# A change to a kernel

A Trainium2 kernel in raw Bass. Each change is traced through the code before it is run; then its result is given, and at the end why.

## The inputs

From the reference program:

~~~python
kernel_name = 'mk_macaron_d1_jaxref_r8_b4f904'
~~~

The reference program's inputs, by name, type and shape:

~~~text
L0_attn_u: float32 [8, 512, 128]
L0_attn_WA: float32 [128, 128]
L0_attn_WB: float32 [128, 128]
L0_attn_WAf: float32 [128, 128]
L0_attn_WBf: float32 [128, 128]
L0_attn_w1: float32 [1, 128]
L0_attn_w2: float32 [1, 128]
L0_attn_b: float32 [1]
L0_attn_Wc: float32 [1, 128]
L0_ffn_centroids: float32 [64, 128]
L0_ffn_expert_biases: float32 [64]
L0_ffn_Ws_up: float32 [128, 64]
L0_ffn_Ws_down: float32 [64, 128]
L0_ffn_W_up: float32 [64, 128, 64]
L0_ffn_W_down: float32 [64, 64, 128]
~~~

## The kernel

This version passes the check below. Parts that the changes do not touch are left out, as marked.

~~~python
from contextlib import ExitStack
import concourse.bass as bass
from concourse import mybir
B, T, D = 8, 512, 128
E, F, TOPK = 64, 64, 8
P = 128
NB = T // P
R = P // E
NJ = F // R
NT = NJ + 1
RING = 5
SLOTS = -(-NT // RING) * RING
LAG = RING + 1
GRING = LAG + 1
ORING = 4
NLOW = (NT // 2 + 1, NT // 2)
AW = D + 2
AS = 256
NPIECE = 4
JP = NJ // NPIECE
NSPLIT = 8
JS = NJ // NSPLIT
VW = 3
LN_EPS = 1e-5
SUM_EPS = 2 * 1e-8
WARM_START, WARM_ROWS = 11, 1
TAKEN = -3.0e38
class Phase:
    def __init__(self, p, q, at, prep=None, norm0=None, mid=None, norm2=None, keep=None, post=None, first=False, use=None):
        self.p, self.q, self.at, self.first, self.late = p, q, at, first, at.get("late")
        self.late_act = at.get("late_act", self.late)
        self.cw_dma = prep is not None and "cw_pack" in at
        self.use = p // 2 if isinstance(p, int) else use
        self.steady_a, self.steady_b = prep is not None and post is not None, prep is not None and mid is not None and norm2 is None
        self.prep, self.norm0, self.mid, self.norm2, self.keep, self.post = prep, norm0, mid, norm2, keep, post
NORM0 = ("stat0", "aggr0", "rstd0", "norm0")
AT_FIRST = {
    "x_t": 15, "x_copy": 15, "x_split": 29, "aff": 18, "sig": 21, "bias": 19, "max": 21, "take": 21,
    "gate": 21, "sum": 21, "inv": 28, "cw_t": 33, "cw_copy": 33,
    "stat0": (7, 8), "aggr0": 8, "rstd0": 9, "shift0": 10, "norm0_act": 11,
    "v": 11, "v_copy": 14, "wu_hi": (None, None, None, 4, 8, 12, 16, 20),
    "wu_lo": (None, None, None, 7, 11, 15, 19, 23), "wd_hi": (None, 3, 6, 10, 14, 18, 22, 24),
# ... lines 43 to 45 left out
AT_SECOND = {
    "x_t": 27, "x_copy": 27, "x_split": 28, "aff": 29, "sig": 30, "bias": 29, "max": 30, "take": 30,
    "gate": 30, "sum": 30, "inv": 34,
    "y_t": 5, "x1": 6, "stat1": (7, 7), "aggr1": 8, "rstd1": 8, "norm1": (9, 10), "xu": 11, "u_t": 14,
    "u_copy": 14, "attn": 17, "tanh": 18, "gamma": 16, "x2": (19, 19),
    "stat2": (20, 21), "aggr2": 21, "rstd2": 22, "norm2": (23, 23),
    "y": 2, "mix": 2,
    "stat0": (11, 12), "aggr0": 13, "rstd0": 13, "norm0": (15, 16),
    "keep": 26,
}
AT_THIRD = {
    "x_t": 4, "x_copy": 4, "x_split": 5, "aff": 7, "sig": 9, "bias": 8, "max": 9, "take": 9,
    "gate": 9, "sum": 9, "inv": 15, "cw_pack": (15, 17), "cw_copy": 23,
    "y_t": 6, "x1": 8, "stat1": (10, 12), "aggr1": 13, "rstd1": 14, "norm1": (16, 18), "xu": 19, "u_t": 22,
    "u_copy": 22, "attn": 25, "tanh": 25, "gamma": 25, "x2": (27, 28),
    "stat2": (29, 30), "aggr2": 30, "rstd2": 31, "norm2": (33, 34),
    "late": 3,
}
AT_STEADY_A = {
    "x_t": 6, "x_copy": 6, "x_split": 9, "aff": 10, "sig": 13, "bias": 11, "max": 13, "take": 13,
    "gate": 13, "sum": 13, "inv": 21, "cw_pack": (21, 23), "cw_copy": 29,
    "y_t": 6,
    "stat0": (20, 22), "aggr0": 24, "rstd0": 25, "norm0": (28, 30),
    "y": 2, "out": 8, "keep": 11,
}
AT_STEADY_B = {
    "x_t": 1, "x_copy": 1, "x_split": 3, "aff": 6, "sig": 8, "bias": 7, "max": 8, "take": 8,
    "gate": 8, "sum": 8, "inv": 15, "cw_pack": (15, 17), "cw_copy": 23,
    "y_t": 6, "x1": 8, "stat1": (10, 12), "aggr1": 13, "rstd1": 14, "norm1": (16, 18), "xu": 19, "u_t": 22,
    "u_copy": 22, "attn": 25, "tanh": 25, "gamma": 25, "x2": (27, 28),
    "stat2": (29, 30), "aggr2": 30, "rstd2": 31, "norm2": (33, 34),
    "y": 2,
}
AT_MID_PREP = {
    "x_t": 27, "x_copy": 27, "x_split": 28, "aff": 29, "sig": 30, "bias": 29, "max": 30, "take": 30,
    "gate": 30, "sum": 30, "inv": 34,
# ... lines 82 to 86 left out
AT_LAST = {
# ... lines 88 to 90 left out
def over_phases(eng, phase):
    phase(Phase(0, 0, AT_FIRST, prep=(0, 0, 1), norm0=1, first=True))
    phase(Phase(1, 1, AT_SECOND, mid=0, norm2=0, prep=(1, 2, 0), keep=0, norm0=2))
    phase(Phase(2, 0, AT_THIRD, prep=(1, 0, 2), mid=1))
    with eng.Fori(2, B - 1) as c:
        phase(Phase(2 * c - 1, 1, AT_STEADY_A, norm2=c - 1, post=c - 2, prep=(c, 2, c - 1), keep=c - 1, norm0=c + 1, use=c - 1))
        phase(Phase(2 * c, 0, AT_STEADY_B, prep=(c, 0, c + 1), mid=c, use=c))
    c = B - 1
    at = {k: v for k, v in AT_STEADY_A.items() if k not in NORM0}
    phase(Phase(2 * c - 1, 1, at, norm2=c - 1, post=c - 2, prep=(c, 2, c - 1), keep=c - 1))
    phase(Phase(2 * c, 0, AT_MID_PREP, mid=c, norm2=c, prep=(c, 2, c)))
    phase(Phase(2 * c + 1, 1, AT_LAST, post=c - 1, keep=c))
def build(nc, x, route_dram, shared_dram, mix_dram, w_up, w_down, out):
    fp32, fp32r = mybir.dt.float32, mybir.dt.float32r
    ALU, ACT, AX = mybir.AluOpType, mybir.ActivationFunctionType, mybir.AxisListType
    ctx = ExitStack()
    with ctx:
        def sb(name, shape, dt=fp32, align=32):
            return ctx.enter_context(nc.sbuf_tensor(name, shape, dt, align_bytes=align))
        def sem(name):
            return ctx.enter_context(nc.semaphore(name))
        ROW, TILE = 512 * 4, P * 4
# ... lines 113 to 118 left out
        x_raw = sb("x_raw", [P, T], fp32, ROW)
        cw = [sb(f"cw{q}", [P, T], fp32, ROW) for q in range(2)]
# ... lines 121 to 123 left out
        x1, x2, x2_kept = (sb(n, [P, NB, D], fp32, ROW) for n in ("x1", "x2", "x2_kept"))
        out_sb = sb("out_sb", [P, NB, D], fp32, ROW)
        normed = [sb(f"normed{k}", [P, NB, D], fp32, ROW) for k in range(3)]
        xu = sb("xu", [P, NB, D], fp32, ROW)
        y_sb = sb("y_sb", [P, T], fp32, ROW)
        SU, SD, SW = 0, P, 2 * P
        A1, A2 = 2 * P, 2 * P + AW
        I1, I2 = A2 + AW, A2 + 2 * AW
        BC = I2 + AW
# ... lines 133 to 135 left out
        e0, e1 = sb("e0", [P, P], fp32, TILE), sb("e1", [P, P], fp32, TILE)
        zeros_r = sb("zeros_r", [P, P], fp32r, TILE)
        mix = sb("mix", [P, BC + 2], fp32, TILE)
        u_mid = sb("u_mid", [P, T + 2], fp32, TILE)
# ... lines 140 to 148 left out
        th, gamma = sb("th", [P, NB]), sb("gamma", [P, NB])
        sig, biased, taken = sb("sig", [P, NB, E]), sb("biased", [P, NB, E]), sb("taken", [P, NB, E])
        top = sb("top", [P, NB, TOPK])
        w_sel, w_dup = sb("w_sel", [P, NB, E + 1]), sb("w_dup", [P, NB, E, R], fp32, TILE)
        w_sum, w_inv = sb("w_sum", [P, NB]), sb("w_inv", [P, NB])
        u16 = mybir.dt.uint16
        w_norm = sb("w_norm", [P, NB, E])
        w_halves, cw_halves = sb("w_halves", [P, NB, 2, P], u16, TILE), sb("cw_halves", [P, NB, 2, P], u16, TILE)
        shift = sb("shift", [P, NB])
        up = [ctx.enter_context(nc.psum_tensor(f"up{i}", [P, T], fp32)) for i in range(RING)]
        y_ps = ctx.enter_context(nc.psum_tensor("y_ps", [P, T], fp32))
        side = ctx.enter_context(nc.psum_tensor("side", [P, 2 * T], fp32))
        side0, side1 = side[:, 0:T], side[:, T:2 * T]
        att = side[:, :].rearrange("p (n c) -> p n c", c=AS)
        aff = side1.rearrange("p (n d) -> p n d", n=NB)[:, :, 0:E]
# ... lines 164 to 181 left out
        norm_done = [sem(f"norm_done{k}") for k in range(3)]
        def pair(name):
            return [sem(f"{name}{q}") for q in range(2)]
        x_turned, x_copied, x_hi_done, x_lo_done = pair("x_turned"), pair("x_copied"), pair("x_hi_done"), pair("x_lo_done")
        aff_done, half_tanh_done = pair("aff_done"), pair("half_tanh_done")
        sig_done, bias_done, top_done, taken_done = pair("sig_done"), pair("bias_done"), pair("top_done"), pair("taken_done")
        sel_done, sum_done, inv_done = pair("sel_done"), pair("sum_done"), pair("inv_done")
        first_dup_done = sem("first_dup_done")
        dup_done, cw_turned, cw_done = pair("dup_done"), pair("cw_turned"), pair("cw_done")
        x1_done, xu_done, u_turned, u_copied = (sem(s) for s in ("x1_done", "xu_done", "u_turned", "u_copied"))
        att_done, tanh_done, gamma_done, mix_done = (sem(s) for s in ("att_done", "tanh_done", "gamma_done", "mix_done"))
        x2_done, kept_done, out_done = sem("x2_done"), sem("kept_done"), sem("out_done")
        w_packed, cw_moved = sem("w_packed"), sem("cw_moved")
        held, power_set, shift_done = sem("held"), sem("power_set"), sem("shift_done")
        norm_from = [x_in, x1, x2]
        norm_from_done = [None, x1_done, x2_done]
        def before(t):
            return (0, t) if t >= 0 else (1, t + SLOTS)
        def low_count(ph, t):
            back, t = before(t)
            return NLOW[t % 2] * (ph.p - back) + t // 2 + 1
        def halves(ph, name, t):
            at = ph.at.get(name, ())
            blocks = [n for h, a in enumerate(at) if a == t for n in range(h * NB // 2, (h + 1) * NB // 2)]
            return blocks, bool(blocks) and blocks[-1] == NB - 1
        def half(h, n):
            return slice(h * n // 2, (h + 1) * n // 2)
        def hold(eng, s, value):
            eng.wait_ge(s, value)
            if not isinstance(value, int):
                eng.sem_inc(held, 1)
        def rows(ap, n):
            return ap[:, n * P:(n + 1) * P]
        def halves_of(ap, n):
            return ap.bitcast(u16).rearrange("p (n c h) -> p n h c", n=n, h=2)
        spread_operands = (w_dup[:, :, :, :], w_sel[:, :, 0:E].unsqueeze(3).to_broadcast([P, NB, E, R]),
                           w_inv[:, :].unsqueeze(2).unsqueeze(3).to_broadcast([P, NB, E, R]))
        block = ctx.enter_context(nc.Block())
        @block.sync
        def _(sp):
            def rows_of(dram, c):
                return dram[bass.ds(c, 1), :, :].rearrange("o (n p) d -> p (o n) d", p=P)
            def load_x(c, wait=True):
                if wait:
                    sp.wait_ge(norm_done[0], c)
                sp.dma_start(x_in[:, :, :], rows_of(x, c)).then_inc(x_in_done, 16)
            def load_res(c, wait=True):
                if wait:
                    sp.wait_ge(x1_done, c)
                sp.dma_start(x_res[:, :, :], rows_of(x, c)).then_inc(x_res_done, 16)
            def store(c):
                sp.wait_ge(out_done, c + 1)
                sp.dma_start(rows_of(out, c), out_sb[:, :, :]).then_inc(out_stored, 16)
            def load_pieces(i):
                js = slice(i * JP, (i + 1) * JP)
                sp.dma_start(wu_raw[:, js, :], w_up[:, js, :]).then_inc(wu_in[i], 16)
                sp.dma_start(wd_raw[:, js, :], w_down[:, js, :]).then_inc(wd_in[i], 16)
            def turn_weights(p):
                hold(sp, w_packed, p - 1)
                sp.dma_start(cw_halves[:, :, :, :].rearrange("p n h c -> p (n h) c"), w_halves[:, :, :, :].rearrange("p n h c -> p (n h c)"),
                             transpose=True).then_inc(cw_moved, 16)
            load_x(0, wait=False)
            sp.dma_start(route[:, :], route_dram).then_inc(route_in, 16)
            sp.dma_start(sm_raw[:, :], shared_dram).then_inc(shared_in, 16)
            load_pieces(0)
            load_pieces(1)
            load_x(1)
            sp.dma_start(mix[:, :], mix_dram).then_inc(mix_in, 16)
            load_pieces(2)
            load_pieces(3)
            load_res(0, wait=False)
            load_x(2)
            load_res(1)
            turn_weights(2)
            with sp.Fori(2, B - 1) as c:
                load_x(c + 1)
                store(c - 2)
                sp.wait_ge(out_stored, 16 * (c - 1))
                load_res(c)
                turn_weights(2 * c - 1)
                turn_weights(2 * c)
            store(B - 3)
            sp.wait_ge(out_stored, 16 * (B - 2))
            load_res(B - 1)
            turn_weights(2 * B - 3)
            store(B - 2)
            for h in range(2):
                sp.wait_ge(out_done, B + h)
                sp.dma_start(rows_of(out, B - 1)[:, half(h, NB), :], out_sb[:, half(h, NB), :]).then_inc(out_stored, 16)
            sp.wait_ge(out_stored, 16 * (B + 1))
        @block.gpsimd
        def _(pool):
            def rstd_of(k, c):
                hold(pool, mv_done[k], c + 1)
                nc.gpsimd.tensor_scalar_add(var_eps[k][:, :], mv[k][:, :, 1], LN_EPS).then_inc(eps_done[k], 1)
                pool.wait_ge(eps_done[k], c + 1)
                nc.gpsimd.tensor_tensor(rstd[k][:, :], var_eps[k][:, :], neg_half[:, :], ALU.pow).then_inc(rstd_done[k], 1)
            def x_split(q, n):
                hold(pool, x_copied[q], n + 1)
                nc.gpsimd.tensor_copy(x_hi[q][:, :], x_raw[:, :]).then_inc(x_hi_done[q], 1)
                pool.wait_ge(x_hi_done[q], n + 1)
                nc.gpsimd.tensor_tensor(x_lo[q][:, :], x_raw[:, :], x_hi[q][:, :].bitcast(fp32),
                                        ALU.subtract).then_inc(x_lo_done[q], 1)
            def low_part(ph, t):
                i = t % GRING
                pool.wait_ge(hi_done, NT * ph.p + t + 1)
                nc.gpsimd.tensor_tensor(g_lo[:, i, :], gated[:, t // 2 % ORING, :], g_hi[:, i, :].bitcast(fp32),
                                        ALU.subtract).then_inc(lo_done[1], 1)
            def pack_weights(ph, h):
                n = ph.prep[0]
                hold(pool, dup_done[1 - ph.q], n + 1 - (ph.q == 1))
                halves = w_norm[:, :, :].bitcast(u16).rearrange("p n (e h) -> p n e h", h=2)[:, :, :, h]
                made = nc.gpsimd.tensor_copy(w_halves[:, :, h, :].rearrange("p n (e r) -> p n e r", r=R),
                                             halves.unsqueeze(3).to_broadcast([P, NB, E, R]))
                if h == 1:
                    made.then_inc(w_packed, 1)
            def split_up(i):
                js = slice(i * JS, (i + 1) * JS)
                if i == 0:
                    pool.wait_ge(first_hi_done, 1)
                else:
                    pool.wait_ge(wu_hi_done, i)
                nc.gpsimd.tensor_tensor(wu_lo[:, js, :], wu_raw[:, js, :], wu_hi[:, js, :].bitcast(fp32),
                                        ALU.subtract).then_inc(wu_lo_done, 1)
            def split_down(i):
                js = slice(i * JS, (i + 1) * JS)
                pool.wait_ge(wd_hi_done, i + 1)
                nc.gpsimd.tensor_tensor(wd_lo[:, js, :], wd_raw[:, js, :], wd_hi[:, js, :].bitcast(fp32),
                                        ALU.subtract).then_inc(wd_lo_done[1], 1)
            def mix_weights():
                pool.wait_ge(route_in, 16)
                pool.wait_ge(mix_in, 16)
                nc.gpsimd.tensor_tensor(mix[:, A1:A1 + D], mix[:, A1:A1 + D], ident[:, :], ALU.subtract).then_inc(mix_done, 1)
            def phase(ph):
                for t in range(SLOTS):
# ... lines 317 to 323 left out
                        split_down(ph.at["wd_lo"].index(t))
                    for k, c in ((0, ph.norm0), (1, ph.mid), (2, ph.mid)):
                        if ph.at.get(f"rstd{k}") == t:
                            rstd_of(k, c)
                    if t in ph.at.get("cw_pack", ()):
                        pack_weights(ph, ph.at["cw_pack"].index(t))
                    if ph.at.get("xu") == t:
                        pool.wait_ge(norm_done[1], ph.mid + 1)
                        nc.gpsimd.tensor_tensor(xu[:, :, :], x1[:, :, :], normed[1][:, :, :], ALU.add).then_inc(xu_done, 1)
                    if ph.at.get("gamma") == t:
                        hold(pool, tanh_done, ph.mid + 1)
                        nc.gpsimd.tensor_scalar(gamma[:, :], th[:, :], 0.5, 0.5, ALU.mult, ALU.add).then_inc(gamma_done, 1)
                    if ph.at.get("keep") == t:
                        if ph.post is not None:
                            pool.wait_ge(out_done, ph.post + 1)
                        hold(pool, x2_done, ph.keep + 1)
                        nc.gpsimd.tensor_copy(x2_kept[:, :, :], x2[:, :, :]).then_inc(kept_done, 1)
                    if ph.at.get("x_split") == t:
                        x_split(1 - ph.q, ph.prep[0])
            nc.gpsimd.memset(neg_half[:, :], -0.5).then_inc(power_set, 1)
            pool.wait_ge(power_set, 1)
            rstd_of(0, 0)
            pool.wait_ge(rstd_done[0], 1)
            nc.gpsimd.tensor_scalar(half_rstd[:, :], rstd[0][:, :], 0.5, None, ALU.mult).then_inc(half_rstd_done, 1)
            pool.wait_ge(sm_hi_done, 1)
            nc.gpsimd.tensor_tensor(sm_lo[:, :], sm_raw[:, :], sm_hi[:, :].bitcast(fp32), ALU.subtract).then_inc(sm_lo_done, 1)
            pool.wait_ge(wu_in[0], 16)
            nc.gpsimd.tensor_copy(wu_hi[:, 0:JS, :], wu_raw[:, 0:JS, :]).then_inc(first_hi_done, 1)
            split_up(0)
            split_up(1)
            pool.wait_ge(first_dup_done, 2)
            split_up(2)
            over_phases(pool, phase)
        @block.scalar
        def _(act):
            def x_copy(q, n):
                act.wait_ge(x_turned[q], n + 1)
                nc.scalar.copy(x_raw[:, :], side1).then_inc(x_copied[q], 1)
            def sigmoid(q, n):
                act.wait_ge(bias_done[q], n + 1)
                nc.scalar.activation(sig[:, :, :], aff, ACT.Tanh, scale=0.5).then_inc(half_tanh_done[q], 1)
                act.wait_ge(half_tanh_done[q], n + 1)
                nc.scalar.activation(sig[:, :, :], sig[:, :, :], ACT.Copy, bias=1.0).then_inc(sig_done[q], 1)
            def cw_copy(q, n):
                act.wait_ge(cw_turned[q], 1 + (n > 0))
                nc.scalar.copy(cw[q][:, :], side0).then_inc(cw_done[q], 1)
            def cw_join(ph):
                act.wait_ge(cw_moved, 16 * (ph.p - 1))
                nc.scalar.copy(halves_of(cw[1 - ph.q][:, :], NB), cw_halves[:, :, :, :]).then_inc(cw_done[1 - ph.q], 1)
            def silu(ph, t):
                i = t % RING
                act.wait_ge(up_done, NT * ph.p + t + 1)
                nc.scalar.activation(up[i][:, :], up[i][:, :], ACT.Silu).then_inc(silu_done, 1)
            def move_shared(ph):
                act.wait_ge(up_done, NT * ph.p + 1)
                act.wait_ge(sh_added, ph.p - 1)
                nc.scalar.copy(sh_low[:, :], up[0][F:P, :]).then_inc(sh_moved, 1)
            def silu_shared(ph):
                act.wait_ge(sh_added, ph.p)
                nc.scalar.activation(up[0][0:F, :], up[0][0:F, :], ACT.Silu).then_inc(silu_done, 1)
            def high_shared(ph):
                act.wait_ge(silu_done, NT * ph.p + 2)
                nc.scalar.copy(g_hi[0:F, 0, :], up[0][0:F, :]).then_inc(hi_done, 1)
            def up_steps(ph, t):
                if ph.first:
# ... lines 389 to 399 left out
            def high_part(ph, t):
                act.wait_ge(gate_done, NJ * ph.p + t)
                src = gated[:, t // 2 % ORING, :] if t % 2 else up[t % RING][:, :]
                nc.scalar.copy(g_hi[:, t % GRING, :], src).then_inc(hi_done, 1)
            def shared_weights():
                nc.scalar.copy(su_both[:, 0:F], sm_hi[:, SU:SU + F].bitcast(fp32)).then_inc(su_done, 1)
                nc.scalar.copy(su_high[:, 0:F], sm_hi[:, SU:SU + F].bitcast(fp32)).then_inc(su_done, 1)
                act.wait_ge(sm_lo_done, 1)
                nc.scalar.copy(su_both[:, F:P], sm_lo[:, SU:SU + F].bitcast(fp32)).then_inc(su_done, 1)
            def y_copy(p):
                act.wait_ge(down_done, NT * p)
                act.wait_ge(y_turned, p - 1)
                nc.scalar.copy(y_sb[:, :], y_ps[:, :]).then_inc(y_copied, 1)
            def u_copy(c):
                act.wait_ge(u_turned, c + 1)
                nc.scalar.copy(u_mid[:, 1:T], side1[:, 1:T])
                nc.scalar.copy(e0[:, 0:1], side1[:, 0:1])
                nc.scalar.copy(e1[:, P - 1:P], side1[:, T - 1:T]).then_inc(u_copied, 1)
            def phase(ph):
                if ph.late is not None:
                    for t in range(ph.late_act + 1):
                        up_steps(ph, t)
                    if ph.first:
                        act.wait_ge(first_cw_half, 1)
                        nc.scalar.copy(cw[0][:, half(0, T)], side0[:, half(0, T)])
                        act.wait_ge(cw_turned[0], 1)
                        nc.scalar.copy(cw[0][:, half(1, T)], side1[:, half(1, T)]).then_inc(cw_done[0], 1)
                    else:
                        cw_copy(ph.q, ph.use)
                    if not ph.first:
                        y_copy(ph.p)
                for t in range(SLOTS):
# ... lines 432 to 443 left out
                        y_copy(ph.p)
                    if ph.at.get("x_copy") == t:
                        x_copy(1 - ph.q, ph.prep[0])
                    if ph.at.get("sig") == t:
                        sigmoid(1 - ph.q, ph.prep[0])
                    if ph.at.get("cw_copy") == t:
                        if ph.cw_dma:
                            cw_join(ph)
                        else:
                            cw_copy(1 - ph.q, ph.prep[0])
                    if ph.at.get("u_copy") == t:
                        u_copy(ph.mid)
                    if ph.at.get("norm0_act") == t:
                        act.wait_ge(x_in_done, 16 * (ph.norm0 + 1))
                        act.wait_ge(shift_done, 1)
                        for m in range(NB):
                            made = nc.scalar.activation(normed[0][:, m, :], x_in[:, m, :], ACT.Identity,
                                                        bias=shift[:, m:m + 1], scale=rstd[0][:, m:m + 1])
                        made.then_inc(norm_done[0], 1)
                    if ph.at.get("tanh") == t:
                        act.wait_ge(att_done, ph.mid + 1)
                        nc.scalar.activation(th[:, :].unsqueeze(2), att[:, :, D:D + 1], ACT.Tanh, bias=b_half[:, :],
                                             scale=0.5).then_inc(tanh_done, 1)
            def split_up(i):
                js = slice(i * JS, (i + 1) * JS)
                act.wait_ge(wu_in[i * NPIECE // NSPLIT], 16)
                nc.scalar.copy(wu_hi[:, js, :], wu_raw[:, js, :]).then_inc(wu_hi_done, 1)
            def split_down(i):
                js = slice(i * JS, (i + 1) * JS)
                act.wait_ge(wd_in[i * NPIECE // NSPLIT], 16)
                nc.scalar.copy(wd_hi[:, js, :], wd_raw[:, js, :]).then_inc(wd_hi_done, 1)
# ... lines 475 to 508 left out
            def stat(k, c, blocks=range(NB), last=True):
                if k == 0:
                    dve.wait_ge(x_in_done, 16 * (c + 1))
                else:
                    dve.wait_ge(norm_from_done[k], c + 1)
                for n in blocks:
                    made = nc.vector.bn_stats(stats[k][:, n, :], norm_from[k][:, n, :])
                if last:
                    made.then_inc(stat_done[k], 1)
            def aggr(k, c):
                hold(dve, stat_done[k], c + 1)
                for n in range(NB):
                    last = nc.vector.bn_aggr(mv[k][:, n, :], stats[k][:, n, :])
                last.then_inc(mv_done[k], 1)
            def norm(k, c, blocks=range(NB), last=True, part=None):
                dve.wait_ge(rstd_done[k], c + 1)
                for n in blocks:
                    made = nc.vector.tensor_scalar(normed[k][:, n, :], norm_from[k][:, n, :], mv[k][:, n, 0:1],
                                                   rstd[k][:, n:n + 1], ALU.subtract, ALU.mult)
                if last:
                    made.then_inc(norm_done[k], 1)
                elif part is not None:
                    made.then_inc(part, 1)
            def add_bias(q, n):
                dve.wait_ge(aff_done[q], n + 1)
                nc.vector.tensor_tensor(biased[:, :, :], aff, bias_b[:, :].unsqueeze(1).to_broadcast([P, NB, E]),
                                        ALU.add).then_inc(bias_done[q], 1)
            def find_top(q, n):
                hold(dve, bias_done[q], n + 1)
                for m in range(NB):
                    last = nc.vector.max(top[:, m, :], biased[:, m, :])
                last.then_inc(top_done[q], 1)
            def take_top(q, n):
                hold(dve, top_done[q], n + 1)
                for m in range(NB):
                    last = nc.vector.match_replace(taken[:, m, :], top[:, m, :], biased[:, m, :], TAKEN)
                last.then_inc(taken_done[q], 1)
            def select(q, n):
                dve.wait_ge(sig_done[q], n + 1)
                dve.wait_ge(taken_done[q], n + 1)
                nc.vector.scalar_tensor_tensor(w_sel[:, :, 0:E], taken[:, :, :], TAKEN, sig[:, :, :],
                                               ALU.is_equal, ALU.mult).then_inc(sel_done[q], 1)
            def sum_up(q, n):
                dve.wait_ge(sel_done[q], n + 1)
                nc.vector.reduce_sum(w_sum[:, :], w_sel[:, :, :], axis=AX.X).then_inc(sum_done[q], 1)
            def invert(q, n):
                dve.wait_ge(sum_done[q], n + 1)
                nc.vector.reciprocal(w_inv[:, :], w_sum[:, :]).then_inc(inv_done[q], 1)
            def spread(q, n, by_dma):
                dve.wait_ge(inv_done[q], n + 1)
                if by_dma:
                    nc.vector.tensor_tensor(w_norm[:, :, :], w_sel[:, :, 0:E], w_inv[:, :].unsqueeze(2).to_broadcast([P, NB, E]),
                                            ALU.mult).then_inc(dup_done[q], 1)
                    return
                nc.vector.tensor_tensor(*spread_operands, ALU.mult).then_inc(dup_done[q], 1)
            def gate(ph, t):
                i = t % RING
                dve.wait_ge(silu_done, NT * ph.p + t + (ph.first or t > 1))
                nc.vector.tensor_tensor(gated[:, t // 2 % ORING, :] if t % 2 else up[i][:, :], up[i][:, :], cw[ph.q][:, :],
                                        ALU.mult).then_inc(gate_done, 1)
            def low_part(ph, t):
                i = t % GRING
                dve.wait_ge(hi_done, NT * ph.p + t + 1)
                if t > 0:
                    nc.vector.tensor_tensor(g_lo[:, i, :], up[t % RING][:, :], g_hi[:, i, :].bitcast(fp32),
                                            ALU.subtract).then_inc(lo_done[0], 1)
                else:
                    rows_of = slice(F, P) if ph.first else slice(0, F)
                    nc.vector.tensor_tensor(g_hi[F:P, i, :], up[0][rows_of, :], g_hi[rows_of, i, :].bitcast(fp32),
                                            ALU.subtract).then_inc(lo_done[0], 1)
            def add_shared(ph):
                dve.wait_ge(sh_moved, ph.p)
                nc.vector.tensor_tensor(up[0][0:F, :], up[0][0:F, :], sh_low[:, :], ALU.add).then_inc(sh_added, 1)
            def split_low(lo, raw, hi, i, made, done):
                js = slice(i * JS, (i + 1) * JS)
                dve.wait_ge(made, i + 1)
                nc.vector.tensor_tensor(lo[:, js, :], raw[:, js, :], hi[:, js, :].bitcast(fp32),
                                        ALU.subtract).then_inc(done, 1)
            def last_sum(p, c):
                dve.wait_ge(y_turned, p)
                dve.wait_ge(kept_done, c + 1)
                nc.vector.scalar_tensor_tensor(out_sb[:, :, :], side_rows[0], 0.5, x2_kept[:, :, :],
                                               ALU.mult, ALU.add).then_inc(out_done, 1)
# ... lines 592 to 690 left out
        def _(pe):
            def keep_busy(n, o, a, b):
                for _ in range(n):
                    nc.tensor.matmul(o, a, b, start=True, stop=True)
            def split_product(o, a, b, start, stop):
                nc.tensor.matmul(o, a[0], b[0], start=start, stop=False)
                nc.tensor.matmul(o, a[0], b[1], start=False, stop=False)
                return nc.tensor.matmul(o, a[1], b[0], start=False, stop=stop)
            def small(a, b):
                return sm_hi[:, a:b], sm_lo[:, a:b]
            def turn(dst, src):
                for n in range(NB):
                    last = nc.tensor.transpose(rows(dst, n), src(n), ident[:, :])
                return last
            def turn_x(q, n, k, c):
                pe.wait_ge(norm_done[k], c + 1)
                turn(side1, lambda m: normed[k][:, m, :]).then_inc(x_turned[q], 1)
            def affinity_blocks(blocks):
                for m in blocks:
                    last = nc.tensor.matmul(aff[:, m, :], rows(x_raw, m), ce_raw[:, :], start=True, stop=True)
                return last
            def affinities(q, n):
                pe.wait_ge(x_copied[q], n + 1)
                affinity_blocks(range(NB)).then_inc(aff_done[q], 1)
            def turn_cw(q, n, first=False):
                def block(m):
                    return w_dup[:, m, :, :].rearrange("p e r -> p (e r)")
                if first:
                    for h in range(2):
                        pe.wait_ge(first_dup_done, h + 1)
                        for m in range(h * NB // 2, (h + 1) * NB // 2):
                            last = nc.tensor.transpose(rows((side0, side1)[h], m), block(m), ident[:, :])
                        last.then_inc((first_cw_half, cw_turned[0])[h], 1)
                else:
                    pe.wait_ge(dup_done[q], n + 1 - (q == 0))
                    turn(side0, block).then_inc(cw_turned[q], 1)
            def turn_y(p):
                pe.wait_ge(y_copied, p)
                turn(side0, lambda m: rows(y_sb, m)).then_inc(y_turned, 1)
            def attention(c):
                pe.wait_ge(u_copied, c + 1)
                pe.wait_ge(mix_done, 1)
                for m in range(NB):
                    o, a = att[:, m, 0:AW], m * P
                    edge = m in (0, NB - 1)
                    nc.tensor.matmul(o, u_mid[:, a:a + P], mix[:, A1:A1 + AW], start=True, stop=False)
                    last = nc.tensor.matmul(o, u_mid[:, a + 1:a + 1 + P], mix[:, A2:A2 + AW], start=False, stop=not edge)
                    if m == 0:
                        last = nc.tensor.matmul(o, e0[:, :], mix[:, I1:I1 + AW], start=False, stop=True)
                    if m == NB - 1:
                        last = nc.tensor.matmul(o, e1[:, :], mix[:, I2:I2 + AW], start=False, stop=True)
                last.then_inc(att_done, 1)
# ... lines 743 to 757 left out
            def down_product(ph, t):
                made, t = low_count(ph, t), before(t)[1]
                pe.wait_ge(lo_done[t % 2], made)
                i = t % GRING
                if t > 0:
                    last = split_product(y_ps[:, :], (wd_hi[:, t - 1, :], wd_lo[:, t - 1, :]), (g_hi[:, i, :], g_lo[:, i, :]),
                                         False, t == NT - 1)
                else:
                    nc.tensor.matmul(y_ps[:, :], sm_hi[:, SD:SD + D], g_hi[:, i, :], start=True, stop=False)
                    last = nc.tensor.matmul(y_ps[:, :], sm_lo[:, SD:SD + D], g_hi[:, i, :], start=False, stop=False)
                last.then_inc(down_done, 1)
            def free_bank(ph, t):
                back, tile = before(t)
                if tile % 2:
                    pe.wait_ge(gate_done, NJ * (ph.p - back) + tile)
                else:
                    pe.wait_ge(lo_done[0], low_count(ph, t))
            def phase(ph):
                q = 1 - ph.q
                for t in range(SLOTS):
# ... lines 778 to 809 left out
                    if ph.at.get("y_t") == t:
                        if ph.steady_a:
                            pe.wait_ge(x2_done, ph.norm2 + 1)
                        else:
                            pe.wait_ge(cw_done[ph.q], ph.use + 1)
                        turn_y(ph.p)
                    if ph.at.get("cw_t") == t:
# ... lines 817 to 819 left out
                    if ph.at.get("u_t") == t:
                        if ph.steady_b:
                            pe.wait_ge(sig_done[q], ph.prep[0] + 1)
                        pe.wait_ge(norm_done[1], ph.mid + 1)
                        turn(side1, lambda m: normed[1][:, m, :]).then_inc(u_turned, 1)
                    if ph.at.get("attn") == t:
                        attention(ph.mid)
            pe.wait_ge(zeros_set, 1)
            keep_busy(WARM_START, y_ps[:, :], zeros_r[:, :], g_hi[:, 0, :])
            pe.wait_ge(consts_set, 1)
            pe.wait_ge(route_in, 16)
            for h in range(2):
                if h == 0:
                    pe.wait_ge(half_normed, 1)
                else:
                    pe.wait_ge(norm_done[0], 1)
                for m in range(h * NB // 2, (h + 1) * NB // 2):
                    last = nc.tensor.transpose(rows(up[2 + h], m), normed[0][:, m, :], ident[:, :])
                last.then_inc(half_turned, 1)
            pe.wait_ge(half_copied, 1)
            affinity_blocks(range(0, NB // 2))
            pe.wait_ge(x_copied[0], 1)
            affinity_blocks(range(NB // 2, NB)).then_inc(aff_done[0], 1)
            pe.wait_ge(first_scaled, 1)
            turn(up[RING - 1], lambda m: normed[1][:, m, :]).then_inc(x_turned[0], 1)
            keep_busy(WARM_ROWS, y_ps[:, :], zeros_r[:, :], g_hi[:, 0, :])
            over_phases(pe, phase)
# ... lines 847 to 854 left out
def kernel(L0_attn_u, L0_attn_WA, L0_attn_WB, L0_attn_WAf, L0_attn_WBf, L0_attn_w1, L0_attn_w2, L0_attn_b, L0_attn_Wc,
# ... lines 856 to 859 left out
    def lay(a):
        return np.ascontiguousarray(a)
# ... lines 862 to 864 left out
    def column(a):
        return np.stack([np.asarray(a).reshape(D), np.zeros(D, np.float32)], axis=1)
    eye, none = np.eye(P, dtype=np.float32), np.zeros((P, 2), np.float32)
    ws_up, ws_down = np.asarray(L0_ffn_Ws_up), np.asarray(L0_ffn_Ws_down)
    route = lay(np.concatenate([eye, np.asarray(L0_ffn_centroids).T, np.tile(np.asarray(L0_ffn_expert_biases), (P, 1))], axis=1))
    shared = lay(np.concatenate([ws_up, ws_up, np.concatenate([ws_down, ws_down])], axis=1))
    mix = lay(np.concatenate([WB, WBf, WB.T, none, WBf.T, none, np.zeros((P, D), np.float32), column(L0_attn_w1),
                              eye, column(L0_attn_w2), np.tile(np.asarray(L0_attn_b), (P, 2))], axis=1))
# ... lines 873 to 876 left out
    args = [nc.dram_tensor(f"in_{k}", a.shape, mybir.dt.from_np(a.dtype), kind="ExternalInput").ap() for k, a in arrays.items()]
    out = nc.dram_tensor("out_0", (B, T, D), mybir.dt.float32, kind="ExternalOutput").ap()
# ... lines 879 to 882 left out
~~~

## The check

Each version is built for the chip and then run in the instruction-level simulator with its race detector on. The run must end, and the outputs must be finite and agree with the reference within bounds. A version can fail by a data race, a semaphore race, a deadlock, NaN or inf, wrong values, a read of memory that it has not written, or a refusal by the build. The simulator fills memory that was never written with NaN and refuses most reads of bytes that still belong to an earlier tile. The race detector takes semaphore waits and drains, with what follows from them, as order. Queue order serves between TensorE's matmuls and transposes, except in the row-tile case below; on another engine it does not order a compute instruction's write after an earlier compute instruction's read, whatever the distance. It also counts as data races, when nothing orders them, two engines on one PSUM bank and 32-partition quadrant, reads included; two matmuls from different row tiles of one tiling mode into one bank and quadrant; and two Pool instructions in which different Q7 cores both read or both write the same 16 partitions, the cores being counted from each operand's start partition. A wait on an engine's compute instruction covers its earlier compute instructions. Most reads of SBUF or PSUM bytes last written under another tensor's name are refused, padding included.

## Change 1, to the kernel above

~~~diff
--- before.py
+++ after.py
@@ -29,11 +29,12 @@
     def __init__(self, p, q, at, prep=None, norm0=None, mid=None, norm2=None, keep=None, post=None, first=False, use=None):
         self.p, self.q, self.at, self.first, self.late = p, q, at, first, at.get("late")
         self.late_act = at.get("late_act", self.late)
-        self.cw_dma = prep is not None and "cw_pack" in at
+        self.cw_dma, self.x_dma = "cw_pack" in at, prep is not None and "x_t" not in at
+        self.y_dma, self.u_dma = "y_join" in at, "u_join" in at
         self.use = p // 2 if isinstance(p, int) else use
         self.steady_a, self.steady_b = prep is not None and post is not None, prep is not None and mid is not None and norm2 is None
         self.prep, self.norm0, self.mid, self.norm2, self.keep, self.post = prep, norm0, mid, norm2, keep, post
-NORM0 = ("stat0", "aggr0", "rstd0", "norm0")
+NORM0 = ("stat0", "aggr0", "rstd0", "norm0", "x_pack", "x_join")
 AT_FIRST = {
     "x_t": 15, "x_copy": 15, "x_split": 29, "aff": 18, "sig": 21, "bias": 19, "max": 21, "take": 21,
     "gate": 21, "sum": 21, "inv": 28, "cw_t": 33, "cw_copy": 33,
@@ -50,29 +51,28 @@
     "u_copy": 14, "attn": 17, "tanh": 18, "gamma": 16, "x2": (19, 19),
     "stat2": (20, 21), "aggr2": 21, "rstd2": 22, "norm2": (23, 23),
     "y": 2, "mix": 2,
-    "stat0": (11, 12), "aggr0": 13, "rstd0": 13, "norm0": (15, 16),
-    "keep": 26,
+    "stat0": (11, 12), "aggr0": 13, "rstd0": 13, "norm0": (15, 16), "x_pack": (23, 25),
+    "keep": 27,
 }
 AT_THIRD = {
-    "x_t": 4, "x_copy": 4, "x_split": 5, "aff": 7, "sig": 9, "bias": 8, "max": 9, "take": 9,
-    "gate": 9, "sum": 9, "inv": 15, "cw_pack": (15, 17), "cw_copy": 23,
+    "x_join": (1, 3), "x_split": 5, "aff": 7, "sig": 9, "bias": 8, "max": 9, "take": 9,
+    "gate": 9, "sum": 9, "inv": 15, "cw_pack": (17, 21), "cw_join": (25, 27),
     "y_t": 6, "x1": 8, "stat1": (10, 12), "aggr1": 13, "rstd1": 14, "norm1": (16, 18), "xu": 19, "u_t": 22,
     "u_copy": 22, "attn": 25, "tanh": 25, "gamma": 25, "x2": (27, 28),
     "stat2": (29, 30), "aggr2": 30, "rstd2": 31, "norm2": (33, 34),
     "late": 3,
 }
 AT_STEADY_A = {
-    "x_t": 6, "x_copy": 6, "x_split": 9, "aff": 10, "sig": 13, "bias": 11, "max": 13, "take": 13,
-    "gate": 13, "sum": 13, "inv": 21, "cw_pack": (21, 23), "cw_copy": 29,
-    "y_t": 6,
-    "stat0": (20, 22), "aggr0": 24, "rstd0": 25, "norm0": (28, 30),
-    "y": 2, "out": 8, "keep": 11,
+    "x_t": 6, "x_copy": 6, "x_split": 11, "aff": 10, "sig": 13, "bias": 11, "max": 13, "take": 13,
+    "gate": 13, "sum": 13, "inv": 21, "cw_pack": (21, 23), "cw_join": (29, 31),
+    "y_t": 6, "out": 8, "keep": 13, "y": 2,
+    "stat0": (16, 17), "aggr0": 18, "rstd0": 19, "norm0": (22, 24), "x_pack": (25, 27), "x_join": (33, 34),
 }
 AT_STEADY_B = {
-    "x_t": 1, "x_copy": 1, "x_split": 3, "aff": 6, "sig": 8, "bias": 7, "max": 8, "take": 8,
-    "gate": 8, "sum": 8, "inv": 15, "cw_pack": (15, 17), "cw_copy": 23,
-    "y_t": 6, "x1": 8, "stat1": (10, 12), "aggr1": 13, "rstd1": 14, "norm1": (16, 18), "xu": 19, "u_t": 22,
-    "u_copy": 22, "attn": 25, "tanh": 25, "gamma": 25, "x2": (27, 28),
+    "x_split": 9, "aff": 6, "sig": 8, "bias": 7, "max": 11, "take": 11,
+    "gate": 12, "sum": 12, "inv": 15, "cw_pack": (25, 26), "cw_join": (29, 30),
+    "y_t": 6, "x1": 7, "stat1": (8, 9), "aggr1": 10, "rstd1": 10, "norm1": (13, 14), "xu": 23, "u_pack": (15, 17), "u_join": (19, 21),
+    "attn": 25, "tanh": 25, "gamma": 25, "x2": (27, 28),
     "stat2": (29, 30), "aggr2": 30, "rstd2": 31, "norm2": (33, 34),
     "y": 2,
 }
@@ -153,7 +153,9 @@
         w_sum, w_inv = sb("w_sum", [P, NB]), sb("w_inv", [P, NB])
         u16 = mybir.dt.uint16
         w_norm = sb("w_norm", [P, NB, E])
-        w_halves, cw_halves = sb("w_halves", [P, NB, 2, P], u16, TILE), sb("cw_halves", [P, NB, 2, P], u16, TILE)
+        w_halves = w_dup[:, :, :, :].rearrange("p n e r -> p (n e r)").bitcast(u16).rearrange("p (h n c) -> p h n c", h=2, n=NB)
+        n_halves = sb("n_halves", [P, 2, NB, P], u16, TILE)
+        cw_turned_halves, n_turned_halves = (sb(n, [P, 2, NB, P], u16, TILE) for n in ("cw_turned_halves", "n_turned_halves"))
         shift = sb("shift", [P, NB])
         up = [ctx.enter_context(nc.psum_tensor(f"up{i}", [P, T], fp32)) for i in range(RING)]
         y_ps = ctx.enter_context(nc.psum_tensor("y_ps", [P, T], fp32))
@@ -191,7 +193,7 @@
         x1_done, xu_done, u_turned, u_copied = (sem(s) for s in ("x1_done", "xu_done", "u_turned", "u_copied"))
         att_done, tanh_done, gamma_done, mix_done = (sem(s) for s in ("att_done", "tanh_done", "gamma_done", "mix_done"))
         x2_done, kept_done, out_done = sem("x2_done"), sem("kept_done"), sem("out_done")
-        w_packed, cw_moved = sem("w_packed"), sem("cw_moved")
+        w_packed, cw_moved, x_packed, x_moved, u_packed, u_moved = (sem(n) for n in ("w_packed", "cw_moved", "x_packed", "x_moved", "u_packed", "u_moved"))
         held, power_set, shift_done = sem("held"), sem("power_set"), sem("shift_done")
         norm_from = [x_in, x1, x2]
         norm_from_done = [None, x1_done, x2_done]
@@ -212,8 +214,12 @@
                 eng.sem_inc(held, 1)
         def rows(ap, n):
             return ap[:, n * P:(n + 1) * P]
-        def halves_of(ap, n):
-            return ap.bitcast(u16).rearrange("p (n c h) -> p n h c", n=n, h=2)
+        def words(ap, h):
+            return ap.bitcast(u16).rearrange("p (c h) -> p c h", h=2)[:, :, h]
+        def blocks_of(ap, h):
+            return ap.bitcast(u16).rearrange("p n (d h) -> p n d h", h=2)[:, :, :, h]
+        def plane(halves, h):
+            return halves[:, h, :, :].rearrange("p n c -> p (n c)")
         spread_operands = (w_dup[:, :, :, :], w_sel[:, :, 0:E].unsqueeze(3).to_broadcast([P, NB, E, R]),
                            w_inv[:, :].unsqueeze(2).unsqueeze(3).to_broadcast([P, NB, E, R]))
         block = ctx.enter_context(nc.Block())
@@ -236,10 +242,18 @@
                 js = slice(i * JP, (i + 1) * JP)
                 sp.dma_start(wu_raw[:, js, :], w_up[:, js, :]).then_inc(wu_in[i], 16)
                 sp.dma_start(wd_raw[:, js, :], w_down[:, js, :]).then_inc(wd_in[i], 16)
+            def turn(halves, turned, done):
+                rows_in = halves.rearrange("p h n c -> p (h n c)") if len(halves.shape) == 4 else halves.rearrange("p h t -> p (h t)")
+                sp.dma_start(turned[:, :, :, :].rearrange("p h n c -> p (h n) c"), rows_in, transpose=True).then_inc(done, 16)
             def turn_weights(p):
                 hold(sp, w_packed, p - 1)
-                sp.dma_start(cw_halves[:, :, :, :].rearrange("p n h c -> p (n h) c"), w_halves[:, :, :, :].rearrange("p n h c -> p (n h c)"),
-                             transpose=True).then_inc(cw_moved, 16)
+                turn(w_halves, cw_turned_halves, cw_moved)
+            def turn_x(c):
+                hold(sp, x_packed, c - 1)
+                turn(n_halves[:, :, :, :], n_turned_halves, x_moved)
+            def turn_u(c):
+                hold(sp, u_packed, c - 1)
+                turn(n_halves[:, :, :, :], n_turned_halves, u_moved)
             load_x(0, wait=False)
             sp.dma_start(route[:, :], route_dram).then_inc(route_in, 16)
             sp.dma_start(sm_raw[:, :], shared_dram).then_inc(shared_in, 16)
@@ -252,6 +266,7 @@
             load_res(0, wait=False)
             load_x(2)
             load_res(1)
+            turn_x(2)
             turn_weights(2)
             with sp.Fori(2, B - 1) as c:
                 load_x(c + 1)
@@ -259,6 +274,8 @@
                 sp.wait_ge(out_stored, 16 * (c - 1))
                 load_res(c)
                 turn_weights(2 * c - 1)
+                turn_x(c + 1)
+                turn_u(c)
                 turn_weights(2 * c)
             store(B - 3)
             sp.wait_ge(out_stored, 16 * (B - 2))
@@ -287,14 +304,40 @@
                 pool.wait_ge(hi_done, NT * ph.p + t + 1)
                 nc.gpsimd.tensor_tensor(g_lo[:, i, :], gated[:, t // 2 % ORING, :], g_hi[:, i, :].bitcast(fp32),
                                         ALU.subtract).then_inc(lo_done[1], 1)
+            def pack(halves, h, made, words_of, value, done):
+                if h == 0:
+                    hold(pool, made, value)
+                last = nc.gpsimd.tensor_copy(halves[:, h, :, :], words_of)
+                if h == 1:
+                    last.then_inc(done, 1)
             def pack_weights(ph, h):
                 n = ph.prep[0]
-                hold(pool, dup_done[1 - ph.q], n + 1 - (ph.q == 1))
-                halves = w_norm[:, :, :].bitcast(u16).rearrange("p n (e h) -> p n e h", h=2)[:, :, :, h]
-                made = nc.gpsimd.tensor_copy(w_halves[:, :, h, :].rearrange("p n (e r) -> p n e r", r=R),
-                                             halves.unsqueeze(3).to_broadcast([P, NB, E, R]))
+                if h == 0:
+                    hold(pool, dup_done[1 - ph.q], n + 1 - (ph.q == 1))
+                made = nc.gpsimd.tensor_copy(w_halves[:, h, :, :].rearrange("p n (e r) -> p n e r", r=R),
+                                             blocks_of(w_norm[:, :, :], h).unsqueeze(3).to_broadcast([P, NB, E, R]))
                 if h == 1:
                     made.then_inc(w_packed, 1)
+            def join_weights(ph, h):
+                q = 1 - ph.q
+                if h == 0:
+                    hold(pool, cw_moved, 16 * (ph.p - 1))
+                made = nc.gpsimd.tensor_copy(words(cw[q][:, :], h), plane(cw_turned_halves, h))
+                if h == 1:
+                    made.then_inc(cw_done[q], 1)
+            def join_x(q, h, moved, value):
+                if h == 0:
+                    hold(pool, moved, value)
+                made = nc.gpsimd.tensor_copy(words(x_raw[:, :], h), plane(n_turned_halves, h))
+                if h == 1:
+                    made.then_inc(x_copied[q], 1)
+            def join_u(c, h):
+                if h == 0:
+                    hold(pool, u_moved, 16 * (c - 1))
+                made = nc.gpsimd.tensor_copy(words(u_mid[:, 1:T], h), plane(n_turned_halves, h)[:, 1:T])
+                if h == 1:
+                    nc.gpsimd.tensor_copy(e0[:, 0:1].bitcast(u16), n_turned_halves[:, :, 0, 0])
+                    nc.gpsimd.tensor_copy(e1[:, P - 1:P].bitcast(u16), n_turned_halves[:, :, NB - 1, P - 1]).then_inc(u_copied, 1)
             def split_up(i):
                 js = slice(i * JS, (i + 1) * JS)
                 if i == 0:
@@ -327,6 +370,19 @@
                             rstd_of(k, c)
                     if t in ph.at.get("cw_pack", ()):
                         pack_weights(ph, ph.at["cw_pack"].index(t))
+                    if t in ph.at.get("cw_join", ()):
+                        join_weights(ph, ph.at["cw_join"].index(t))
+                    if t in ph.at.get("x_pack", ()):
+                        h = ph.at["x_pack"].index(t)
+                        pack(n_halves, h, norm_done[0], blocks_of(normed[0][:, :, :], h), ph.norm0 + 1, x_packed)
+                    if t in ph.at.get("x_join", ()):
+                        c = ph.norm0 if ph.norm0 is not None else ph.prep[2]
+                        join_x(1, ph.at["x_join"].index(t), x_moved, 16 * (c - 1))
+                    if t in ph.at.get("u_pack", ()):
+                        h = ph.at["u_pack"].index(t)
+                        pack(n_halves, h, norm_done[1], blocks_of(normed[1][:, :, :], h), ph.mid + 1, u_packed)
+                    if t in ph.at.get("u_join", ()):
+                        join_u(ph.mid, ph.at["u_join"].index(t))
                     if ph.at.get("xu") == t:
                         pool.wait_ge(norm_done[1], ph.mid + 1)
                         nc.gpsimd.tensor_tensor(xu[:, :, :], x1[:, :, :], normed[1][:, :, :], ALU.add).then_inc(xu_done, 1)
@@ -357,7 +413,7 @@
         @block.scalar
         def _(act):
             def x_copy(q, n):
-                act.wait_ge(x_turned[q], n + 1)
+                act.wait_ge(x_turned[q], n + 1 if q == 0 else 1 + (n > 0))
                 nc.scalar.copy(x_raw[:, :], side1).then_inc(x_copied[q], 1)
             def sigmoid(q, n):
                 act.wait_ge(bias_done[q], n + 1)
@@ -367,9 +423,6 @@
             def cw_copy(q, n):
                 act.wait_ge(cw_turned[q], 1 + (n > 0))
                 nc.scalar.copy(cw[q][:, :], side0).then_inc(cw_done[q], 1)
-            def cw_join(ph):
-                act.wait_ge(cw_moved, 16 * (ph.p - 1))
-                nc.scalar.copy(halves_of(cw[1 - ph.q][:, :], NB), cw_halves[:, :, :, :]).then_inc(cw_done[1 - ph.q], 1)
             def silu(ph, t):
                 i = t % RING
                 act.wait_ge(up_done, NT * ph.p + t + 1)
@@ -447,10 +500,7 @@
                     if ph.at.get("sig") == t:
                         sigmoid(1 - ph.q, ph.prep[0])
                     if ph.at.get("cw_copy") == t:
-                        if ph.cw_dma:
-                            cw_join(ph)
-                        else:
-                            cw_copy(1 - ph.q, ph.prep[0])
+                        cw_copy(1 - ph.q, ph.prep[0])
                     if ph.at.get("u_copy") == t:
                         u_copy(ph.mid)
                     if ph.at.get("norm0_act") == t:
@@ -823,6 +873,8 @@
                         pe.wait_ge(norm_done[1], ph.mid + 1)
                         turn(side1, lambda m: normed[1][:, m, :]).then_inc(u_turned, 1)
                     if ph.at.get("attn") == t:
+                        if ph.u_dma:
+                            pe.wait_ge(sig_done[q], ph.prep[0] + 1)
                         attention(ph.mid)
             pe.wait_ge(zeros_set, 1)
             keep_busy(WARM_START, y_ps[:, :], zeros_r[:, :], g_hi[:, 0, :])
~~~

### Trace

1. The diff, hunk by hunk.
   - `Phase`: `cw_dma` loses its `prep` test; `x_dma`, `y_dma` and `u_dma` are added. `NORM0` gains `x_pack` and `x_join`.
   - Tables: `AT_SECOND` gains `x_pack`. `AT_THIRD` and `AT_STEADY_A` gain joins. `AT_STEADY_B` drops `x_t`, `x_copy`, `u_t` and `u_copy` and gains `u_pack` and `u_join`. `AT_MID_PREP` has no hunk.
   - Buffers: `w_halves` becomes a u16 view of `w_dup`; `n_halves`, `cw_turned_halves` and `n_turned_halves` are [P, 2, 4, 128] u16.
   - Semaphores: `x_packed`, `x_moved`, `u_packed`, `u_moved`. The helpers `words`, `blocks_of` and `plane` are added.
   - SP: `turn_x` and `turn_u` join the transposing stream.
   - Pool: `pack`, `join_weights`, `join_x` and `join_u`.
   - ACT: the `x_copy` wait changes and `cw_join` goes. PE: a `sig_done` wait before attention if `u_dma`.

2. Shapes and space. `w_dup` holds 4*64*2 = 512 fp32 per partition, which is 1024 u16 and equals 2*4*128. Each new half tensor is 2 KiB; two 2 KiB tensors become three, a growth of 2 KiB per partition. The transposes are issued from SP in 2-byte dtype into SBUF, as the Trainium skill requires for DMA transpose. The `e0` copy moves [P,2] to [P,2]. Shapes agree.

3. Does writing `w_halves` overrun a PE transpose still reading `w_dup`? In phase 2 `turn_cw` precedes the affinities on PE, and `pack_weights` holds on `dup_done[1] >= 2`, which descends from `aff_done`. A wait on a PE instruction covers its earlier ones. Later packs follow Pool's own wait on `cw_moved` in `join_weights`, so the DMA's read has ended. Closed there.

4. SP order against Pool order. SP issues `turn_x(2)`, `turn_weights(2)`, then per trip weights 2c-1, x c+1, u c, weights 2c. Pool packs x in phase 1 (23, 25) and weights in phase 2 (17, 21); then in A weights (21, 23) and x (25, 27); then in B u (15, 17) and weights (25, 26). For c=2 the thresholds are `w_packed >= 2`, `x_packed >= 2`, `u_packed >= 1`, `w_packed >= 3`. The orders match, so no cycle forms here.

5. Sharing of `n_halves` between x and u. Pool passes `x_moved` in `join_x` before `u_pack` writes, so the DMA has read the buffer. `turn_u` waits for `u_packed`, which covers Pool's earlier reads of `n_turned_halves`. The reverse direction runs through `u_moved` and the next `x_packed`. Ordered both ways.

6. `x_copied[1]` by hand. Phase 0 makes it 1 (ACT); phase 2 makes it 2 (Pool, with `x_moved >= 16`). Phase A for c=2..6 makes it 3 to 7, and phase 2c asks n+1 = c+1, so c=2 needs 3 and c=6 needs 7. Phase 13 drops the join through `NORM0`. Phase 14 with q=1, n=7 copies on ACT, if `AT_MID_PREP` keeps its printed `x_t` at 27, making it 8. The `x_turned[1]` count is then only 2, which the altered wait `1 + (n > 0)` meets. That count was adjusted.

7. `x_raw` reuse. In phase A, `x_split` at 11 precedes `x_pack` at 25 and the `x_moved` hold, so the join's write follows that read; `dup_done` covers the affinities. In phase 2 the join at t=1 follows `x_split` at t=28 of phase 1, but the `x_pack` there was at 23 and 25, so `x_moved >= 16` does not cover that split. Whether Pool's `low_part` waits at t=1 cover it lies in the omitted lines of Pool's `phase`. This remains open as a possibility.

8. The same count for the u path. `u_turned` is incremented by `turn(side1, lambda m: normed[1][:, m, :]).then_inc(u_turned, 1)`, run where a phase has `u_t`. Before the change: phase 1 (mid 0), phase 2 (mid 1), steady B c=2..6, phase 14 (mid 7), giving 1 up to 8. After it, steady B has no `u_t`, and `join_u` increments `u_copied`, not `u_turned`.

9. Phase 14 is `Phase(2 * c, 0, AT_MID_PREP, mid=c, ...)` with c=7. Its u rows are in left-out lines, but the diff does not touch them, and the passing kernel's only way to fill `u_mid` was `u_t` with `u_copy`. So ACT still runs `u_copy(7)`, whose first line is the untouched `act.wait_ge(u_turned, c + 1)`, that is 8. At that point the increments are phase 1, phase 2 and phase 14's own: 3. No printed line adds the five missing ones. ACT cannot pass the wait.

10. What hangs behind it. `u_copied` stays at 7 (two ACT copies plus five joins), while `attention(7)` waits for 8. PE stalls, ACT never issues later silu work, `att_done` never reaches 8, and the last `out_done` counts never arrive, so SP waits in its closing stores. This is certain on every schedule.

11. PSUM in steady B: attention writes both `side` banks. `side0` is read by the x1 step before `norm_done[1]`, hence before `u_copied`. `side1` holds `aff`, and the new `sig_done` wait at `attn` replaces the one that left with `u_t`; the sigmoid follows `bias_done`, so both readers have finished.

12. `u_mid` rewritten by `join_u`: the previous attention's reads are covered by Pool's `tanh_done` wait at gamma. `cw[q]` rewritten by `join_weights`: earlier gates are covered by Pool's `hi_done` waits, since `high_part` waits for `gate_done`. `normed[0]` rewritten by DVE at 22 follows `rstd_done[0]`, which Pool issues after its earlier pack. These close.

13. Weighing: the starved `u_turned` wait of 8 against 3 increments is certain; the phase 2 `x_raw` overlap is only possible and rests on unseen lines. The forecast is a hang in the last middle phase, with ACT waiting for `u_turned`.

Verdict before the run: it deadlocks (chance of passing: 4 in 100).

### Result

The version failed with a data race.

~~~text
RaceCondition: Single-core race (core 0)
WRITE(x_raw) without proper synchronization with prior op READ(x_raw) which is Pool instruction #72, but this WRITE is only synchronized with Pool instructions through #71.
Prior Instruction I-277 :  PL TensorTensor wait:S[x_hi_done0]>=2 out=[dt.float32r@x_lo0_set:[[512, 128], [1, 512]]] in=[dt.float32@x_raw_set:[[512, 128], [1, 512]], dt.float32@x_hi0_set:[[512, 128], [1, 512]]] op=AluOpType.subtract  update:S[x_lo_done0]++1
Current Instruction I-283 :  PL TensorCopy wait:S[x_moved]>=16 out=[dt.uint16@x_raw_set:[[1024, 128], [2, 512]]] in=[dt.uint16@n_turned_halves_set:[[1024, 128], [1, 512]]] 
~~~

## Trying a fix

Step 7: the message's READ is phase 1's `x_split` (I-277), its WRITE phase 2's `join_x` (I-283); `x_moved >= 16` descends only from the pack at 25, before slot 28. Steps 8 to 10 hold for `u_turned` too, so its wait needs mending.

~~~diff
--- before.py
+++ after.py
@@ -52,5 +52,5 @@
     "stat2": (20, 21), "aggr2": 21, "rstd2": 22, "norm2": (23, 23),
     "y": 2, "mix": 2,
-    "stat0": (11, 12), "aggr0": 13, "rstd0": 13, "norm0": (15, 16), "x_pack": (23, 25),
+    "stat0": (11, 12), "aggr0": 13, "rstd0": 13, "norm0": (15, 16), "x_pack": (29, 31),
     "keep": 27,
 }
@@ -465,5 +465,5 @@
                 nc.scalar.copy(y_sb[:, :], y_ps[:, :]).then_inc(y_copied, 1)
             def u_copy(c):
-                act.wait_ge(u_turned, c + 1)
+                act.wait_ge(u_turned, min(c, 2) + 1)
                 nc.scalar.copy(u_mid[:, 1:T], side1[:, 1:T])
                 nc.scalar.copy(e0[:, 0:1], side1[:, 0:1])
~~~

With the pack at 29 and 31, `x_packed` covers both `x_split` reads at 28, and `turn_x` and `x_moved` carry that order to the join. `u_copy` then asks for 1, 2 and 3, the counts that its three transposes give. `normed[0]` is next rewritten behind a later `rstd_done[0]`. No buffer or semaphore is added. Left-out waits in other phases may still hide a race, so a pass is likely but not certain. Chance of passing: 69 in 100.

The patched version passed the check.

The pass bears out the race and shows that the patched version ends, but no run tested the `u_turned` hunk alone or met its hang, and the patched version was not run on a chip. The patch cures the race by placing the pack after the split. The transpose now waits for the second half of the pack at slot 31 instead of at slot 25. "descends only from the pack at 25" is false: SP also waits for `x1_done` in `load_res(1)`, though that too precedes slot 28.

## Why change 1 failed

The deciding rule is the check's: off TensorE, queue order does not order a compute instruction's write after an earlier compute instruction's read, so Pool's own order is no cover. In the passing kernel ACT wrote `x_raw` after `x_turned`; PE's wait for `x_lo` in the left-out lines likely covered the split. For the second fault, a wait for at least a count passes only if the remaining increments can reach that count.

On a chip, likely only the checker objects: both operands start at the same partition, and the Trainium skill's GPSIMD page says a core starts the next Pool instruction after finishing its share of the last, so each core's read precedes its own write. Not run.

The trace in hindsight. Step 13 went wrong. Step 7 had the exact pair but left it "open as a possibility", and step 13 ranked it below the hang. The join sits at slot 1 of the third phase and the starved wait in the next-to-last one, so a race there would be reported long before the hang.

Step 7 left open whether Pool's `low_part` waits cover the read. Its printed wait is on `hi_done`, an ACT count. ACT reaches it through gate and silu, and none of the printed waits on that path names `x_lo_done`. The matmuls that use the new `x_lo` belong to the third phase, whose tiles have likely hardly begun at slot 1; those lines are left out.

Steps 8 to 10 stand by count. The patched version asks for `min(c, 2) + 1`, which is 3 for c=7, so it lacks the fault.

To carry over. When a buffer's writer moves onto the queue of an engine other than TensorE that also reads it, find a semaphore wait or a drain covering the last read; here, the DMA's wait covers only those of Pool's reads that preceded the pack. Rank two faults by where each is met in the program before preferring the one that looks more certain.
